# A change to a kernel

A Trainium2 kernel in Tile for eight cores. Each change is traced through the code before it is run; then its result is given, and at the end why.

## The inputs

From the reference program:

~~~python
kernel_name = 'mk_seq_postln_d1_jaxref_r8_caba97'
~~~

The reference program's inputs, by name, type and shape, before any split over the cores:

~~~text
L0_attn_x: bfloat16 [8, 256, 128]
L0_attn_gamma: bfloat16 [128]
L0_attn_beta: bfloat16 [128]
L0_attn_w_qkv: bfloat16 [384, 128]
L0_ffn_wq: bfloat16 [128, 128]
L0_ffn_wk: bfloat16 [32, 128]
L0_ffn_wv: bfloat16 [32, 128]
L0_ffn_wo: bfloat16 [128, 128]
L0_ffn_q_gain: bfloat16 [16]
L0_ffn_k_gain: bfloat16 [4]
L0_ffn_fc_s1: bfloat16 [8, 128, 64]
L0_ffn_fc_s2: bfloat16 [8, 512, 64]
L0_ffn_fc_mix: bfloat16 [8, 512, 128]
L0_ffn_fc_logits: bfloat16 [8]
L0_ffn_pj_s1: bfloat16 [8, 512, 64]
L0_ffn_pj_s2: bfloat16 [8, 128, 64]
L0_ffn_pj_mix: bfloat16 [8, 128, 512]
L0_ffn_pj_logits: bfloat16 [8]
~~~

## The kernel

This version passes the check below.

~~~python
import math
import ml_dtypes
import numpy as np
import concourse.bass as bass
from concourse import mybir
from concourse.libnrt import PhysicalAddress, get_dma_mask_from_physical
BF = mybir.dt.bfloat16
F32 = mybir.dt.float32
U32 = mybir.dt.uint32
ALU = mybir.AluOpType
ACT = mybir.ActivationFunctionType
AX = mybir.AxisListType
ET = mybir.EngineType
LN_EPS = 1e-5
EPS = 1e-6
ISQ8 = 8.0 ** -0.5
def input_shard_spec():
    return {"L0_attn_x": (("core_a", "core_b", "hbm"), None, None)}
def _consts():
    p = np.arange(128)
    maskj = (((p[:, None] // 8) % 4) == np.arange(4)[None, :]).astype(np.float64)
    t = np.arange(256, dtype=np.float32)
    inv = 1.0 / 10000.0 ** (np.arange(0, 8, 2, dtype=np.float32) / 8)
    fr = np.outer(t, inv).astype(np.float32)
    cos, sin = np.cos(fr), np.sin(fr)
    cs = np.concatenate([cos, cos, sin, sin], axis=1)
    cs = cs.reshape(2, 128, 16).transpose(1, 0, 2).reshape(128, 32)
    cf = np.concatenate([cs, maskj], axis=1).astype(np.float32)
    return np.ascontiguousarray(cf)
def _bc(ap, pos, n):
    u = ap.unsqueeze(pos)
    shape = list(u.shape)
    shape[pos] = n
    return u.broadcast_to(shape)
def kernel(tc, ins, outs):
    nc = tc.nc
    out = outs[0]
    x = ins["L0_attn_x"]
    V, S, G, T, SP = nc.vector, nc.scalar, nc.gpsimd, nc.tensor, nc.sync
    cf_d = nc.inline_tensor(_consts(), name="cf_const")
    with (
        tc.sbuf_pool(name="sb", bufs=1) as sb,
        tc.psum_pool(name="pm", bufs=1) as pm,
    ):
        uid = [0]
        def st(shape, dt=BF, name=None):
            uid[0] += 1
            return sb.tile(shape, dt, name=f"{name or 't'}_{uid[0]}")
        BUFS = {"sc": 4, "mid": 2, "w": 1, "po": 1}
        def pt_(tag, shape, dt=F32):
            uid[0] += 1
            return pm.tile(shape, dt, name=f"{tag}_{uid[0]}", tag=tag, bufs=BUFS[tag])
        cf = st([128, 36], F32, "cf")
        xall = st([128, 2, 128], BF, "x")
        xt = [xall[:, t] for t in range(2)]
        wqkv = st([128, 3, 128], BF, "wqkv")
        w2n = st([128, 128], BF, "w2n")
        w2kv = st([64, 128], BF, "w2kv")
        won = st([128, 128], BF, "won")
        gb = st([128, 2], BF, "gb")
        gains = st([128, 20], BF, "gains")
        lg = st([128, 2, 8], BF, "lg")
        ident = st([128, 128], BF, "ident")[:]
        causal = st([128, 128], BF, "causal")[:]
        maskf = cf[:, 32:36]
        ln_eps = st([128, 1], F32, "eps")
        vaug = [st([128, 16, 9], BF, f"va{t}") for t in range(2)]
        vaug2 = [st([128, 4, 9], BF, f"vb{t}") for t in range(2)]
        qp = [st([128, 20, 32], BF, f"qp{t}") for t in range(2)]
        names = ("fc", "pj")
        nin = {"fc": 2, "pj": 8}
        nt_in = {"fc": 1, "pj": 4}
        nt_out = {"fc": 4, "pj": 1}
        S1 = {n: st([128, nt_in[n], 128], BF, f"s1{n}") for n in names}
        S2 = {n: [st([128, nt_out[n], 128], BF, f"s2{n}") for _ in range(2)] for n in names}
        WM = {n: [st([128, nt_out[n], nin[n] * 64], BF, f"wm{n}") for _ in range(2)] for n in names}
        D = [st([128, 24, 64], BF, f"D{k}") for k in range(2)]
        mine = st([128, 2, 128], BF, "mine")
        every = st([128, 8, 2, 128], BF, "every")
        with tc.manual_schedule(engines={ET.PE, ET.Activation, ET.DVE, ET.Pool, ET.SP}):
            SP.dma_start(xall[:], x[0].rearrange("(t p) e -> p t e", p=128))
            SP.dma_start(wqkv[:], ins["L0_attn_w_qkv"].rearrange("(c p) e -> p c e", p=128))
            for i, n in enumerate(("L0_ffn_fc_logits", "L0_ffn_pj_logits")):
                SP.dma_start(lg[:, i, :], _bc(ins[n][:], 0, 128))
            SP.dma_start(cf[:], cf_d[:, :])
            S.dma_start(gb[:, 0:1], ins["L0_attn_gamma"][:].unsqueeze(1))
            S.dma_start(gb[:, 1:2], ins["L0_attn_beta"][:].unsqueeze(1))
            S.preload_act_table_set("natural_log_exp_and_others")
            G.memset(ident, 0.0)
            G.affine_select(out=ident, in_=ident, pattern=[[-1, 128]], compare_op=ALU.not_equal,
                            fill=1.0, base=0, channel_multiplier=1)
            G.dma_start(w2n[:], ins["L0_ffn_wq"][:, :])
            G.dma_start(w2kv[0:32, :], ins["L0_ffn_wk"][:, :])
            G.dma_start(w2kv[32:64, :], ins["L0_ffn_wv"][:, :])
            G.memset(causal, 1.0)
            G.affine_select(out=causal, in_=causal, pattern=[[1, 128]], compare_op=ALU.is_ge,
                            fill=0.0, base=0, channel_multiplier=-1)
            G.dma_start(gains[:, 0:16], _bc(ins["L0_ffn_q_gain"][:], 0, 128))
            G.dma_start(gains[:, 16:20], _bc(ins["L0_ffn_k_gain"][:], 0, 128))
            G.dma_start(won[:], ins["L0_ffn_wo"][:, :])
            V.memset(ln_eps[:], LN_EPS)
            for v in vaug + vaug2:
                V.memset(v[:], 1.0)
            for v in qp:
                V.memset(v[:], 0.0)
            for n in names:
                for k in range(2):
                    V.memset(S2[n][k][:], 0.0)
            mv1 = st([128, 2, 2], F32, "mv")
            bs1 = [st([128, 6], F32, "bs") for _ in range(2)]
            for t in range(2):
                V.bn_stats(bs1[t][:], xt[t])
            for t in range(2):
                V.bn_aggr(mv1[:, t], bs1[t][:])
            ln1 = st([128, 2], F32, "ln1")
            rs1 = st([128, 2], F32, "rs1")
            S.activation(ln1[:], mv1[:, :, 1], ACT.Ln, bias=ln_eps[:])
            S.activation(rs1[:], ln1[:], ACT.Exp, scale=-0.5)
            wT = st([128, 3, 128], BF, "wT")
            pw3 = pt_("w", [128, 3, 128], BF)
            for c in range(3):
                T.transpose(pw3[:, c, :], wqkv[:, c, :], ident)
            S.copy(wT[:], pw3[:])
            xn = [st([128, 128], BF, f"xn{t}") for t in range(2)]
            xnT = [st([128, 128], BF, f"xnT{t}") for t in range(2)]
            psx = [pt_("sc", [128, 128], BF) for _ in range(2)]
            for t in range(2):
                V.tensor_scalar(xn[t][:], xt[t], mv1[:, t, 0:1], rs1[:, t : t + 1], ALU.subtract, ALU.mult)
                T.transpose(psx[t][:], xn[t][:], ident)
            top = st([128, 2, 8], F32, "top")
            idx = st([128, 2, 8], U32, "idx")
            lgf = st([128, 2, 8], F32, "lgf")
            V.tensor_copy(lgf[:], lg[:])
            for t in range(2):
                V.tensor_scalar(xnT[t][:], psx[t][:], gb[:, 0:1], gb[:, 1:2], ALU.mult, ALU.add)
            for i in (1, 0):
                V.max(top[:, i, :], lgf[:, i, :])
            for i in (1, 0):
                V.max_index(idx[:, i, :], top[:, i, :], lgf[:, i, :])
            def vload(E, i, k):
                return E.value_load(idx[0:1, i, k : k + 1], min_val=0, max_val=7)
            def load_bank(i, k, r, parts):
                n = names[i]
                if "w" in parts:
                    SP.dma_start(
                        WM[n][k][:],
                        ins[f"L0_ffn_{n}_mix"][bass.ds(r, 1)].rearrange("b (t p) e -> p (b t) e", p=128),
                    )
                if "1" in parts:
                    SP.dma_start(
                        S1[n][:, :, bass.ts(k, 64)],
                        ins[f"L0_ffn_{n}_s1"][bass.ds(r, 1)].rearrange("b (t p) e -> p (b t) e", p=128),
                    )
                if "2" in parts:
                    s2v = ins[f"L0_ffn_{n}_s2"][bass.ds(r, 1)].rearrange("b (t a p) e -> a p (b t) e", a=2, p=64)
                    for a in range(2):
                        SP.dma_start(S2[n][k][64 * a : 64 * a + 64, :, bass.ts(a, 64)], s2v[a])
            rp = [vload(SP, 1, k) for k in range(2)]
            for k in range(2):
                load_bank(1, k, rp[k], "w")
            rf = [vload(SP, 0, k) for k in range(2)]
            for k in range(2):
                load_bank(0, k, rf[k], "w2")
            for k in range(2):
                load_bank(0, k, rf[k], "1")
            for k in range(2):
                load_bank(1, k, rp[k], "12")
            qbd = [st([128, 4, 128], BF, f"qbd{t}") for t in range(2)]
            kT = [st([128, 128], BF, f"kT{t}") for t in range(2)]
            pqa = [pt_("mid", [128, 2, 128]) for _ in range(2)]
            pqb = [pt_(("w", "po")[t], [128, 128]) for t in range(2)]
            pv_ = pt_("sc", [128, 2, 128])
            for t in range(2):
                T.matmul(pqa[t][:, 0, :], lhsT=wT[:, 0, :], rhs=xnT[t][:], start=True, stop=True)
                T.matmul(pqa[t][:, 1, :], lhsT=wT[:, 1, :], rhs=xnT[t][:], start=True, stop=True)
                T.matmul(pqb[t][:], lhsT=wT[:, 0, :], rhs=xnT[t][:], start=True, stop=True)
            for t in range(2):
                T.matmul(pv_[:, t, :], lhsT=xnT[t][:], rhs=wT[:, 2, :], start=True, stop=True)
            def qk_evac(t):
                V.tensor_tensor(qbd[t][:, 0:2], _bc(pqa[t][:, 0, :], 1, 2), _bc(maskf[:, 0:2], 2, 128), ALU.mult)
                for j in (2, 3):
                    S.activation(qbd[t][:, j, :], pqb[t][:], ACT.Copy, scale=maskf[:, j : j + 1])
                V.tensor_copy(kT[t][:], pqa[t][:, 1, :])
            def v_evac():
                for t in range(2):
                    V.tensor_copy(vaug[t][:, :, 0:8], pv_[:, t, :].rearrange("p (h d) -> p h d", d=8))
            qk2 = [st([128, 5, 128], BF, f"qk2{t}") for t in range(2)]
            q2 = [v[:, 0:4] for v in qk2]
            k2 = [v[:, 4] for v in qk2]
            x2T = [st([128, 128], BF, f"x2T{t}") for t in range(2)]
            po_all = pt_("po", [128, 2, 16, 9])
            half = [(0, 0, g) for g in range(4)] + [(1, 1, g) for g in range(4)] + [(1, 0, g) for g in range(4)]
            UN = [(a, t, kt, g) for a in range(2) for (t, kt, g) in half]
            sct, pt = {}, {}
            def score(n):
                a, t, kt, g = UN[n]
                K, q, k = ((32, qbd, kT), (8, q2, k2))[a]
                sct[n] = pt_("sc", [128, 4, 128])
                T.matmul(
                    sct[n][:], lhsT=k[kt][32 * g : 32 * g + K, :], rhs=q[t][32 * g : 32 * g + K, :, :],
                    start=True, stop=True, tile_position=(32 * g, 0),
                )
            def ex(n):
                pt[n] = st([128, 4, 128], BF, "p")
                S.activation(pt[n][:], sct[n][:], ACT.Exp, scale=ISQ8)
            def mask(n, E=V):
                if E is V:
                    V.tensor_tensor(pt[n][:], pt[n][:], _bc(causal, 1, 4), ALU.mult)
                else:
                    G.affine_select(
                        out=pt[n][:], in_=pt[n][:], pattern=[[0, 4], [1, 128]],
                        compare_op=ALU.is_ge, fill=0.0, base=0, channel_multiplier=-1,
                    )
            def pv(n):
                a, t, kt, g = UN[n]
                for j in range(4):
                    h = 4 * g + j
                    v = vaug2[kt][:, g, :] if a else vaug[kt][:, h, :]
                    ns = [n] if t == 0 else [n - 4, n]
                    for i, m in enumerate(ns):
                        mk = UN[m][2]
                        v = vaug2[mk][:, g, :] if a else vaug[mk][:, h, :]
                        T.matmul(
                            po_all[:, t, h, :], lhsT=pt[m][:, j, :], rhs=v,
                            start=(i == 0), stop=(i == len(ns) - 1),
                        )
            def norm(t):
                rc = st([128, 16], F32, "rc")
                V.reciprocal(rc[:], po_all[:, t, :, 8])
                o = st([128, 16, 8], BF, "o")
                V.tensor_tensor(o[:], po_all[:, t, :, 0:8], _bc(rc[:], 2, 8), ALU.mult)
                return o[:].rearrange("p h d -> p (h d)")
            wc = st([128, 352], BF, "wc")
            cx = {}
            cmean = st([128, 2], F32, "cm")
            def prep_wc_s():
                junk = st([128, 128], BF, "junk")
                for i, (w, n) in enumerate(((w2n, 128), (w2kv, 64))):
                    S.activation(junk[:n], w[:], ACT.Copy, scale=1.0 / 128, accum_out=cmean[:n, i : i + 1])
            def prep_wc_a():
                for i, (k, w, n) in enumerate((("q", w2n, 128), ("kv", w2kv, 64))):
                    cx[k] = st([128, 128], BF, "cw")
                    V.tensor_scalar(cx[k][:n], w[:], cmean[:n, i : i + 1], None, ALU.subtract)
            def prep_wc_b():
                pq = pt_("w", [128, 192], BF)
                T.transpose(pq[:, 0:128], cx["q"][:], ident)
                T.transpose(pq[:, 128:192], cx["kv"][:64], ident[:64, :64])
                cx["p"] = pq
            def prep_wc_c():
                pq = cx["p"]
                V.tensor_copy(
                    wc[:, 0:128].rearrange("p (j g d) -> p j g d", j=4, g=4),
                    pq[:, 0:128].rearrange("p (g j d) -> p j g d", j=4, g=4),
                )
                V.tensor_copy(wc[:, 128:160], pq[:, 128:160])
                V.tensor_copy(wc[:, 320:352], pq[:, 160:192])
            def prep_wc_r():
                wv_ = wc[:, 0:160].rearrange("p (s h d) -> p s h d", h=2, d=4)
                wr_ = wc[:, 160:320].rearrange("p (s h d) -> p s h d", h=2, d=4)
                G.tensor_copy(wr_[:, :, 0, :], wv_[:, :, 1, :])
                G.tensor_scalar(wr_[:, :, 1, :], wv_[:, :, 0, :], -1.0, None, ALU.mult)
            tab = [st([128, 2, 20, 8], F32, "tab") for _ in range(2)]
            gsg = st([128, 20], F32, "gsg")
            def prep_tab(t):
                if t == 0:
                    G.tensor_copy(
                        gsg[:, 0:16].rearrange("p (j g) -> p j g", j=4),
                        gains[:, 0:16].rearrange("p (g j) -> p j g", j=4),
                    )
                    G.tensor_copy(gsg[:, 16:20], gains[:, 16:20])
                for i in range(2):
                    G.tensor_tensor(
                        tab[t][:, i], _bc(gsg[:], 2, 8),
                        _bc(cf[:, t * 16 + i * 8 : t * 16 + i * 8 + 8], 1, 20), ALU.mult,
                    )
            cc_ = st([128, 3], F32, "cc")
            e2 = st([128, 2, 2], F32, "e2")
            def coef_a():
                V.tensor_tensor(e2[:], top[:, :, 0:2], _bc(top[:, :, 0], 2, 2), ALU.subtract)
                S.activation(e2[:], e2[:], ACT.Exp)
            def coef_b():
                sm = st([128, 2], F32, "sm")
                ii = st([128, 2], U32, "ii")
                V.tensor_reduce(sm[:], e2[:], AX.X, ALU.add)
                V.tensor_scalar(ii[:], idx[:, 0, 0:2], 1, None, ALU.bitwise_and)
                V.reciprocal(sm[:], sm[:])
                odd = st([128, 2], F32, "odd")
                ccol = st([128, 2], F32, "ccol")
                for k in range(2):
                    pk = slice(64 * k, 64 * k + 64)
                    V.tensor_tensor(ccol[pk, :], e2[pk, :, k], sm[pk, :], ALU.mult)
                    V.tensor_copy(odd[pk, 1:2], ii[pk, k : k + 1])
                V.tensor_tensor(cc_[:, 1:2], odd[:, 1:2], ccol[:, 0:1], ALU.mult)
                V.tensor_tensor(cc_[:, 0:1], ccol[:, 0:1], cc_[:, 1:2], ALU.subtract)
                V.tensor_copy(cc_[:, 2:3], ccol[:, 1:2])
            def evac(E, dst, src):
                (V.tensor_copy if E is V else S.copy)(dst, src)
            woT = st([128, 128], BF, "woT")
            A = [st([128, 128], BF, f"A{d}") for d in range(2)]
            T2f = st([128, 2, 512], BF, "T2f")
            Wfc = st([128, 512], BF, "Wfc")
            WoFc = st([128, 512], BF, "WoFc")
            s1T = st([128, 512], BF, "s1T")
            T2p = st([128, 8, 128], BF, "T2p")
            Wpj = st([128, 4, 128], BF, "Wpj")
            wp = {}
            def roll(k, h):
                if h == 0:
                    wp["r", k] = vload(G, 1, k)
                src = WM["pj"][k][:, 0].rearrange("p (d g) -> p g d", g=8)
                G.tensor_copy(D[k][:, bass.ds((16, 8)[h] - wp["r", k], 8), :], src)
            def wo_pe():
                wp["wo"] = pt_("w", [128, 128], BF)
                T.transpose(wp["wo"][:], won[:], ident)
            def a_pe():
                wp["a"] = pt_("w", [128, 128], BF)
                T.transpose(wp["a"][:], S1["fc"][:, 0, :], ident)
            def a_ev(E):
                for d in range(2):
                    V.tensor_scalar(A[d][:], wp["a"][:], cc_[:, d : d + 1], None, ALU.mult)
            def t2f_pe(g, ts=range(4)):
                if ts[0] == 0:
                    wp["t", g] = pt_("w", [128, 512])
                p2 = wp["t", g]
                for t in ts:
                    for k in range(2):
                        T.matmul(
                            p2[64 * k : 64 * k + 64, bass.ts(t, 128)],
                            lhsT=WM["fc"][k][:, t, :].rearrange("p (d g) -> p g d", g=2)[:, g, :],
                            rhs=S2["fc"][k][:, t, :], start=True, stop=True, tile_position=(0, 64 * k),
                        )
            def wfc_pe():
                wp["f"] = pt_("w", [128, 512])
                for d in range(2):
                    for g in range(2):
                        T.matmul(
                            wp["f"][64 * g : 64 * g + 64, :], lhsT=A[d][:, bass.ts(g, 64)],
                            rhs=T2f[:, (g + d) % 2, :], start=(d == 0), stop=(d == 1), tile_position=(0, 64 * g),
                        )
            def wofc_pe():
                wp["of"] = pt_("w", [128, 512])
                T.matmul(wp["of"][:], lhsT=won[:], rhs=Wfc[:], start=True, stop=True)
            def s1p_pe():
                wp["s1"] = pt_("w", [128, 512], BF)
                for t in range(4):
                    T.transpose(wp["s1"][:, bass.ts(t, 128)], S1["pj"][:, t, :], ident)
            def s1p_ev():
                V.tensor_scalar(s1T[:], wp["s1"][:], cc_[:, 2:3], None, ALU.mult)
            def t2p_pe(h):
                p2 = wp["p", h] = pt_("w", [128, 4, 128])
                for g in range(4):
                    for k in range(2):
                        T.matmul(
                            p2[64 * k : 64 * k + 64, g, :], lhsT=D[k][:, 8 + 4 * h + g, :],
                            rhs=S2["pj"][k][:, 0, :], start=True, stop=True, tile_position=(0, 64 * k),
                        )
            def wpj_pe():
                pw = wp["pj"] = pt_("w", [128, 4, 128])
                for g in range(8):
                    T.matmul(
                        pw[64 * (g % 2) : 64 * (g % 2) + 64, g // 2, :],
                        lhsT=s1T[:, bass.ts(g, 64)], rhs=T2p[:, g, :], start=True, stop=True,
                        tile_position=(0, 64 * (g % 2)),
                    )
            c = [dict(), dict()]
            def ch_T0(t):
                c[t]["ps"] = pt_("mid", [128, 128])
                T.matmul(c[t]["ps"][:], lhsT=xt[t], rhs=ident, start=True, stop=False)
            def ch_T1(t):
                T.matmul(c[t]["ps"][:], lhsT=c[t]["o"], rhs=ident, start=False, stop=True)
            def ch_y(t, E):
                yT = c[t]["yT"] = st([128, 128], BF, "yT")
                y = c[t]["y"] = st([128, 128], BF, "y")
                if E is V:
                    evac(V, yT[:], c[t]["ps"][:])
                V.tensor_tensor(y[:], c[t]["o"], xt[t], ALU.add)
                if E is not V:
                    evac(E, yT[:], c[t]["ps"][:])
                bs = st([128, 6], F32, "bs")
                mv = c[t]["mv"] = st([128, 2], F32, "mv")
                V.bn_stats(bs[:], y[:])
                V.bn_aggr(mv[:], bs[:])
            def ch_pp(t):
                c[t]["pa"] = pt_("mid", [128, 160])
                T.matmul(c[t]["pa"][:], lhsT=c[t]["yT"][:], rhs=wc[:, 0:160], start=True, stop=True)
                c[t]["pp"] = pt_("mid", [128, 352])
                T.matmul(c[t]["pp"][:], lhsT=c[t]["yT"][:], rhs=wc[:], start=True, stop=True)
            def ch_u(t):
                ms = c[t]["ms"] = st([128, 22], F32, "ms")
                u1 = c[t]["u1"] = st([128, 1], F32, "u1")
                v = c[t]["mv"][:, 1:2]
                V.tensor_scalar(u1[:], v, EPS * (1 + EPS), EPS * EPS * LN_EPS, ALU.mult, ALU.add)
                V.tensor_scalar(ms[:, 20:21], v, 1 - EPS * EPS, EPS * LN_EPS * (1 - EPS), ALU.mult, ALU.add)
                V.tensor_scalar(ms[:, 21:22], v, 1 - EPS * (1 + EPS), LN_EPS * (1 - EPS * EPS), ALU.mult, ALU.add)
            def p3(ap):
                return ap.rearrange("p (s d) -> p s d", d=8)
            def ch_sq(t):
                c[t]["sq"] = st([128, 20, 8], F32, "sq")
                S.activation(c[t]["sq"][:], p3(c[t]["pa"][:]), ACT.Square, scale=ISQ8)
            def ch_t1(t):
                c[t]["t1"] = st([128, 20, 8], F32, "t1")
                V.tensor_tensor(c[t]["t1"][:], p3(c[t]["pp"][:, 0:160]), tab[t][:, 0], ALU.mult)
            def ch_red(t):
                V.tensor_reduce(c[t]["ms"][:, 0:20], c[t]["sq"][:], AX.X, ALU.add)
            def ch_ln(t):
                rr = c[t]["rr"] = st([128, 22], F32, "rr")
                S.activation(rr[:], c[t]["ms"][:], ACT.Ln, bias=c[t]["u1"][:])
            def ch_exp(t):
                rr = c[t]["rr"]
                S.activation(rr[:], rr[:], ACT.Exp, scale=-0.5)
            def ch_t2(t):
                t2 = st([128, 20, 8], F32, "t2")
                V.tensor_tensor(t2[:], p3(c[t]["pp"][:, 160:320]), tab[t][:, 1], ALU.mult)
                V.tensor_tensor(c[t]["t1"][:], c[t]["t1"][:], t2[:], ALU.add)
            def ch_qp(t):
                V.tensor_tensor(qp[t][:, :, 0:8], c[t]["t1"][:], _bc(c[t]["rr"][:, 0:20], 2, 8), ALU.mult)
            def ch_vb(t):
                V.tensor_scalar(vaug2[t][:, :, 0:8], p3(c[t]["pp"][:, 320:352]),
                                c[t]["rr"][:, 20:21], None, ALU.mult)
            def ch_tr(t):
                p = c[t]["pt"] = pt_("mid", [128, 5, 128], BF)
                for s in (4, 0, 1, 2, 3):
                    T.transpose(p[:, s, :], qp[t][:, 4 * s : 4 * s + 4, :].rearrange("p a b -> p (a b)"), ident)
            def ch_ev(t):
                p = c[t]["pt"]
                V.tensor_copy(qk2[t][:], p[:])
            def x2_a(t):
                xx = c[t]["xx"] = st([128, 128], BF, "x2")
                V.tensor_scalar(xx[:], c[t]["y"][:], c[t]["mv"][:, 0:1], c[t]["rr"][:, 21:22],
                                ALU.subtract, ALU.mult)
            def x2_b(t):
                c[t]["px"] = pt_("w", [128, 128], BF)
                T.transpose(c[t]["px"][:], c[t]["xx"][:], ident)
            def x2_c(t):
                V.tensor_copy(x2T[t][:], c[t]["px"][:])
            f = [dict(), dict()]
            def f_T(t):
                f[t]["ps"] = pt_("w", [128, 128], BF)
                T.transpose(f[t]["ps"][:], f[t]["o"], ident)
                f[t]["yT"] = st([128, 128], BF, "y2T")
                V.tensor_copy(f[t]["yT"][:], f[t]["ps"][:])
            def f_h(t):
                yT = f[t]["yT"]
                if t:
                    pa, pb = pt_("sc", [128, 2, 128]), pt_("sc", [128, 2, 128])
                    f[t]["ph"] = (pa[:], pb[:])
                    dst = [pa[:, 0], pa[:, 1], pb[:, 0], pb[:, 1]]
                    f[t]["px"] = pt_("sc", [128, 128])
                    f[t]["pj"] = pt_("mid", [128, 128])
                else:
                    pa = pt_("mid", [128, 4, 128])
                    f[t]["ph"] = (pa[:],)
                    dst = [pa[:, i] for i in range(4)]
                    f[t]["px"] = pt_("mid", [128, 128])
                px = f[t]["px"]
                for i in range(4):
                    cs = bass.ts(i, 128)
                    T.matmul(dst[i], lhsT=Wfc[:, cs], rhs=x2T[t][:], start=True, stop=False)
                    T.matmul(dst[i], lhsT=WoFc[:, cs], rhs=yT[:], start=False, stop=True)
                T.matmul(px[:], lhsT=x2T[t][:], rhs=ident, start=True, stop=False)
                T.matmul(px[:], lhsT=yT[:], rhs=woT[:], start=False, stop=True)
            def f_r(t):
                ph, px = f[t]["ph"], f[t]["px"]
                hs = f[t]["hs"] = st([128, 4, 128], BF, "hs")
                hr = st([128, 4, 128], BF, "hr")
                n = 2 if t else 4
                V.tensor_scalar(hr[:, 0:n], ph[0], 0.0, None, ALU.max)
                V.tensor_tensor(hs[:, 0:n], hr[:, 0:n], hr[:, 0:n], ALU.mult)
                if t:
                    S.activation(hr[:, 2:4], ph[1], ACT.Relu)
                    S.activation(hs[:, 2:4], hr[:, 2:4], ACT.Square)
                ss = f[t]["ss"] = st([128, 1], F32, "ss")
                sqj = st([128, 128], F32, "sqj")
                x3 = f[t]["x3"] = st([128, 128], F32, "x3")
                S.activation(sqj[:], px[:], ACT.Square, accum_out=ss[:])
                S.copy(x3[:], px[:])
                V.tensor_scalar(ss[:], ss[:], 1.0 / 128, EPS, ALU.mult, ALU.add)
                V.reciprocal(ss[:], ss[:])
            def f_p(t):
                if t == 0:
                    f[t]["pj"] = pt_("mid", [128, 128])
                pj, hs = f[t]["pj"], f[t]["hs"]
                for i in range(4):
                    T.matmul(pj[:], lhsT=hs[:, i, :], rhs=Wpj[:, i, :], start=(i == 0), stop=(i == 3))
                x4 = f[t]["x4"] = st([128, 128], F32, "x4")
                V.scalar_tensor_tensor(x4[:], pj[:], f[t]["ss"][:], f[t]["x3"][:], ALU.mult, ALU.add)
                bs = st([128, 6], F32, "bs")
                mv = f[t]["mv"] = st([128, 2], F32, "mv")
                V.bn_stats(bs[:], x4[:])
                V.bn_aggr(mv[:], bs[:])
            def f_n(t):
                rs = st([128, 2], F32, "rs")
                mv = f[t]["mv"]
                S.activation(rs[:, 0:1], mv[:, 1:2], ACT.Ln, bias=ln_eps[:])
                S.activation(rs[:, 1:2], rs[:, 0:1], ACT.Exp, scale=-0.5)
                V.tensor_scalar(mine[:, t, :], f[t]["x4"][:], mv[:, 0:1], rs[:, 1:2], ALU.subtract, ALU.mult)
            prep_wc_s()
            prep_wc_a()
            qk_evac(0)
            qk_evac(1)
            v_evac()
            prep_wc_b()
            prep_wc_c()
            for n in range(4):
                score(n)
            prep_tab(0)
            prep_wc_r()
            coef_a()
            ch_T0(0)
            wo_pe()
            ex(0); ex(1)
            evac(V, woT[:], wp["wo"][:])
            mask(0); mask(1)
            score(4); score(5); pv(0); pv(1)
            ex(2); mask(2); ex(3); coef_b(); mask(3)
            score(6); score(7); pv(2); pv(3)
            ex(4); mask(4, G); ex(5); mask(5, G)
            c[0]["o"] = norm(0)
            score(8); score(9); ch_T1(0)
            ex(6); mask(6, G); ex(7); mask(7, G)
            prep_tab(1); roll(0, 0); roll(0, 1); roll(1, 0); roll(1, 1)
            ch_y(0, V)
            score(10); score(11)
            a_pe(); ch_pp(0)
            ex(8); ch_u(0); a_ev(V)
            ex(9); ch_sq(0); ch_t1(0); ch_red(0)
            pv(8); pv(9)
            ex(10); ch_ln(0); ch_t2(0); pv(10)
            t2f_pe(0)
            ex(11); ch_exp(0); evac(S, T2f[:, 0], wp["t", 0][:])
            ch_qp(0); ch_vb(0)
            pv(11); ch_T0(1)
            ch_tr(0)
            t2f_pe(1, (0, 1))
            c[1]["o"] = norm(1)
            ch_ev(0)
            ch_T1(1)
            ch_y(1, S)
            for n in range(12, 16):
                score(n)
            t2f_pe(1, (2, 3))
            evac(S, T2f[:, 1], wp["t", 1][:])
            ch_pp(1)
            ch_u(1)
            ex(12); mask(12); ch_sq(1); ch_t1(1)
            wfc_pe()
            ch_red(1)
            ex(13); ch_ln(1); mask(13); ch_t2(1)
            ex(14); ch_exp(1); mask(14)
            ch_qp(1); ch_vb(1)
            ex(15); pv(12); pv(13); mask(15); evac(S, Wfc[:], wp["f"][:])
            ch_tr(1)
            ch_ev(1)
            wofc_pe()
            pv(14); pv(15)
            for n in range(16, 20):
                score(n)
            evac(S, WoFc[:], wp["of"][:])
            f[0]["o"] = norm(0)
            x2_a(0); x2_b(0); x2_c(0)
            f_T(0)
            s1p_pe(); s1p_ev()
            ex(16); mask(16, G); ex(17); mask(17, G)
            score(20); score(21)
            f_h(0)
            x2_a(1)
            t2p_pe(0)
            evac(V, T2p[:, 0:4], wp["p", 0][:])
            ex(18); mask(18, G); ex(19); mask(19, G)
            score(22); score(23)
            t2p_pe(1)
            evac(V, T2p[:, 4:8], wp["p", 1][:])
            ex(20); ex(21); f_r(0)
            wpj_pe()
            evac(V, Wpj[:], wp["pj"][:])
            pv(20); pv(21)
            x2_b(1); x2_c(1)
            ex(22); pv(22); ex(23); pv(23)
            f[1]["o"] = norm(1)
            f_p(0)
            f_T(1)
            f_h(1)
            f_n(0)
            f_r(1)
            f_p(1)
            f_n(1)
        with tc.collective(replica_groups=[list(range(8))], shared_outs=[every[:]], sems=1) as cc:
            (recv,) = cc.sems
            for arm in tc.SwitchCoreId([ET.Pool, ET.SP, ET.Activation], n=512):
                rank = arm.logical % 8
                base = arm.pa.phys - arm.pa.pnc
                peers = {}
                for q in range(8):
                    pa = PhysicalAddress.from_phys(base + q, node_id=arm.pa.node_id)
                    peers[pa.to_logical() % 8] = pa
                if rank:
                    dst = peers[0]
                    mask = get_dma_mask_from_physical(arm.pa.phys, dst.phys)
                    cc.remote_dma(
                        every[:, rank], mine[:], remote_sem=recv, pid=dst.pnc,
                        routing_id=dst.rid, dma_engine_mask=mask,
                    )
                else:
                    inc = sum(
                        bin(get_dma_mask_from_physical(peers[r].phys, arm.pa.phys)).count("1")
                        for r in range(1, 8)
                    )
                    cc.wait_entry_barrier(synchronizes=[every[:]])
                    SP.dma_start(out[0].rearrange("(t p) e -> p t e", p=128), mine[:])
                    cc.wait_inc(recv, inc, acquire=[every[:]])
                    for t, E in enumerate((SP, S)):
                        E.dma_start(
                            out[1:8, 128 * t : 128 * t + 128, :].rearrange("r p e -> p r e"),
                            every[:, 1:8, t, :],
                        )
~~~

## The check

Each version is built for the chip and then run in the instruction-level simulator with its race detector on. The run must end, and the outputs must be finite and agree with the reference within bounds. A version can fail by a data race, a semaphore race, a deadlock, NaN or inf, wrong values, a read of memory that it has not written, or a refusal by the build. The simulator fills memory that was never written with NaN and refuses most reads of bytes that still belong to an earlier tile. Tile gives a tile its slot at its first write; tiles of one tag take their slots in the order in which the code first writes them, while other ready work may be reordered; a deadlock over slots is found when the kernel is built. The race detector takes semaphore waits and drains, with what follows from them, as order. Queue order serves between TensorE's matmuls and transposes, except in the row-tile case below; on another engine it does not order a compute instruction's write after an earlier compute instruction's read, whatever the distance. It also counts as data races, when nothing orders them, two engines on one PSUM bank and 32-partition quadrant, reads included; two matmuls from different row tiles of one tiling mode into one bank and quadrant; and two Pool instructions in which different Q7 cores both read or both write the same 16 partitions, the cores being counted from each operand's start partition. A wait on an engine's compute instruction covers its earlier compute instructions. Most reads of SBUF or PSUM bytes last written under another tensor's name are refused, padding included.

## Change 1, to the kernel above

~~~diff
--- before.py
+++ after.py
@@ -137,6 +137,8 @@
                 V.max(top[:, i, :], lgf[:, i, :])
             for i in (1, 0):
                 V.max_index(idx[:, i, :], top[:, i, :], lgf[:, i, :])
+            e2 = st([128, 2, 2], F32, "e2")
+            V.tensor_tensor(e2[:], top[:, :, 0:2], _bc(top[:, :, 0], 2, 2), ALU.subtract)
             def vload(E, i, k):
                 return E.value_load(idx[0:1, i, k : k + 1], min_val=0, max_val=7)
             def load_bank(i, k, r, parts):
@@ -274,10 +276,6 @@
                         _bc(cf[:, t * 16 + i * 8 : t * 16 + i * 8 + 8], 1, 20), ALU.mult,
                     )
             cc_ = st([128, 3], F32, "cc")
-            e2 = st([128, 2, 2], F32, "e2")
-            def coef_a():
-                V.tensor_tensor(e2[:], top[:, :, 0:2], _bc(top[:, :, 0], 2, 2), ALU.subtract)
-                S.activation(e2[:], e2[:], ACT.Exp)
             def coef_b():
                 sm = st([128, 2], F32, "sm")
                 ii = st([128, 2], U32, "ii")
@@ -495,6 +493,7 @@
                 S.activation(rs[:, 1:2], rs[:, 0:1], ACT.Exp, scale=-0.5)
                 V.tensor_scalar(mine[:, t, :], f[t]["x4"][:], mv[:, 0:1], rs[:, 1:2], ALU.subtract, ALU.mult)
             prep_wc_s()
+            S.activation(e2[:], e2[:], ACT.Exp)
             prep_wc_a()
             qk_evac(0)
             qk_evac(1)
@@ -505,14 +504,14 @@
                 score(n)
             prep_tab(0)
             prep_wc_r()
-            coef_a()
             ch_T0(0)
             wo_pe()
+            coef_b()
             ex(0); ex(1)
-            evac(V, woT[:], wp["wo"][:])
             mask(0); mask(1)
             score(4); score(5); pv(0); pv(1)
-            ex(2); mask(2); ex(3); coef_b(); mask(3)
+            ex(2); mask(2); ex(3); mask(3)
+            evac(V, woT[:], wp["wo"][:])
             score(6); score(7); pv(2); pv(3)
             ex(4); mask(4, G); ex(5); mask(5, G)
             c[0]["o"] = norm(0)
@@ -521,43 +520,44 @@
             prep_tab(1); roll(0, 0); roll(0, 1); roll(1, 0); roll(1, 1)
             ch_y(0, V)
             score(10); score(11)
-            a_pe(); ch_pp(0)
-            ex(8); ch_u(0); a_ev(V)
+            ch_pp(0)
+            ex(8); ch_u(0)
             ex(9); ch_sq(0); ch_t1(0); ch_red(0)
             pv(8); pv(9)
-            ex(10); ch_ln(0); ch_t2(0); pv(10)
+            ex(10); ch_ln(0); ch_t2(0); a_pe(); a_ev(V); pv(10)
             t2f_pe(0)
             ex(11); ch_exp(0); evac(S, T2f[:, 0], wp["t", 0][:])
-            ch_qp(0); ch_vb(0)
+            ch_qp(0)
             pv(11); ch_T0(1)
+            c[1]["o"] = norm(1)
             ch_tr(0)
+            ch_T1(1)
             t2f_pe(1, (0, 1))
-            c[1]["o"] = norm(1)
             ch_ev(0)
-            ch_T1(1)
+            ch_vb(0)
             ch_y(1, S)
+            ch_pp(1)
             for n in range(12, 16):
                 score(n)
             t2f_pe(1, (2, 3))
+            ch_u(1)
+            ch_sq(1); ch_t1(1); ch_red(1)
+            ex(12); ch_ln(1); ch_t2(1); mask(12)
+            ex(13); ch_exp(1); mask(13); ch_qp(1);
             evac(S, T2f[:, 1], wp["t", 1][:])
-            ch_pp(1)
-            ch_u(1)
-            ex(12); mask(12); ch_sq(1); ch_t1(1)
+            ex(14); mask(14); ch_vb(1); ex(15)
             wfc_pe()
-            ch_red(1)
-            ex(13); ch_ln(1); mask(13); ch_t2(1)
-            ex(14); ch_exp(1); mask(14)
-            ch_qp(1); ch_vb(1)
-            ex(15); pv(12); pv(13); mask(15); evac(S, Wfc[:], wp["f"][:])
             ch_tr(1)
             ch_ev(1)
-            wofc_pe()
-            pv(14); pv(15)
+            mask(15)
+            pv(12); pv(13); pv(14); pv(15)
             for n in range(16, 20):
                 score(n)
-            evac(S, WoFc[:], wp["of"][:])
+            evac(S, Wfc[:], wp["f"][:])
             f[0]["o"] = norm(0)
-            x2_a(0); x2_b(0); x2_c(0)
+            wofc_pe()
+            x2_a(0); evac(V, WoFc[:], wp["of"][:])
+            x2_b(0); x2_c(0)
             f_T(0)
             s1p_pe(); s1p_ev()
             ex(16); mask(16, G); ex(17); mask(17, G)
~~~

### Trace

1. The diff, hunk by hunk.
- Hunk 1: `e2` is created and its subtract issued on VectorE right after `V.max_index`. It touches `top` and `e2`.
- Hunk 2: the old `e2` and `coef_a` are removed.
- Hunk 3: the Exp on `e2` goes to ScalarE between `prep_wc_s()` and `prep_wc_a()`.
- Hunk 4: the `coef_a()` call goes; `coef_b()` moves before `ex(0)`; the `woT` copy moves after `mask(3)`. PSUM tag `w`.
- Hunk 5: `a_pe`/`a_ev` move after `ch_t2(0)`; `ch_vb(0)` moves after `ch_ev(0)`; `norm(1)` moves before `ch_tr(0)`, `ch_T1(1)` directly after it; the t=1 chain, `Wfc`, `wofc_pe` and the `WoFc` copy are reordered. Tags `w`, `mid`, `sc`, `po`.

2. Hunks 1 to 3. Does `e2` have its bytes before the first read? `V.max` writes `top[:, i, :]` for both i, all 8 columns, and the subtract reads columns 0:2 and 0 afterwards. `[128,2,2]` against `_bc(top[:, :, 0], 2, 2)`, also `[128,2,2]`, fits. The Exp comes later in the code, and `coef_b` reads `e2` only after that. The VectorE to ScalarE to VectorE dependences go through tile accesses, which Tile turns into semaphores. No remaining call names `coef_a`. `idx`, read by `coef_b`, is written well before. The operands are all SBUF fp32 or U32 as they were, so engine legality is unchanged in kind. This closes on `V.max(top[:, i, :], lgf[:, i, :])`.

3. Tag `w` has one slot: `BUFS = {"sc": 4, "mid": 2, "w": 1, "po": 1}`. The new sequence is `wo`, `a`, `t0`, `t1`, `f`, `of`, then `px`.
- `wo`: its reader is the VectorE copy after `mask(3)`. The next writer, `a_pe`, comes much later on TensorE. VectorE reaches that copy after masks 0 to 3, which need `ex(0)` to `ex(3)` and scores 0 to 3, all ahead of `a_pe`. No cycle.
- `a`: read by `a_ev(V)` after `ch_t2(0)`, whose inputs come from `ch_pp(0)`, ahead of `a_pe` on TensorE. `cc_` was filled by `coef_b`. Then `t2f_pe(0)` follows.
- `t0`: read on ScalarE after `ex(11)` and `ch_exp(0)`. The latter needs `ch_red(0)` and `ch_u(0)`, both earlier. `t2f_pe(1, (0, 1))` can take the slot once that copy ends.

These three hand over without a loop, provided the instructions between them proceed.

4. Tag `mid` has two slots, call them M0 and M1. First writes in code order, up to `pt(1)`: `pqa[0]`, `pqa[1]`, `ps(0)`, `pa(0)`, `pp(0)`, `ps(1)`, `pt(0)`, `pa(1)`, `pp(1)`, `pt(1)`. Hand run:
- `pqa[0]` in M0 and `pqa[1]` in M1; both are read by `qk_evac`.
- `ch_T0(0)`: `ps(0)` in M0. `ch_pp(0)`: `pa(0)` in M1. `ps(0)` is free after `ch_y(0, V)` copies `yT`, so `pp(0)` takes M0.
- `pa(0)` has one reader, `ch_sq(0)`. After it M1 is free, and `ch_T0(1)` writes `ps(1)` there.
- `pp(0)` has three readers: `ch_t1` (`pp[:, 0:160]`), `ch_t2` (`pp[:, 160:320]`) and `ch_vb` (`c[t]["pp"][:, 320:352]`).

The fourth trip, `pt(0)`, needs M0 or M1. Which is free at `ch_tr(0)`?

5. The old order had `ch_qp(0); ch_vb(0)` before `ch_tr(0)` and `ch_ev(0)`, so the last reader of `pp(0)` ran first and M0 came free. The new order is:
`ch_qp(0)` / `pv(11); ch_T0(1)` / `c[1]["o"] = norm(1)` / `ch_tr(0)` / `ch_T1(1)` / `t2f_pe(1, (0, 1))` / `ch_ev(0)` / `ch_vb(0)` / `ch_y(1, S)`.

M0 path: `ch_tr(0)` on TensorE waits for release of `pp(0)`, which needs `ch_vb(0)`. On VectorE `ch_vb(0)` stands behind `ch_ev(0)`, which does `V.tensor_copy(qk2[t][:], p[:])` with `p = c[t]["pt"]`, written by `ch_tr(0)`. That is a circle: `ch_tr(0)`, `ch_vb(0)`, `ch_ev(0)`, `ch_tr(0)`.

6. Can M1 open the circle? `ps(1)` is released only after `ch_T1(1)` completes the sum and `ch_y(1, S)` copies it. `ch_T1(1)` is on TensorE behind `ch_tr(0)`, and the `ch_y(1, S)` copy on ScalarE needs it. So M1 is held by an instruction queued behind the blocked transpose. Both slots are held at once, and whichever slot an allocator picks first does not matter.

7. Can reordering rescue it? `with tc.manual_schedule(engines={ET.PE, ET.Activation, ET.DVE, ET.Pool, ET.SP})` names every engine used here, which reads as each queue following the code. VectorE is strict FIFO in the Trainium skill's account of the engine queues, so a waiting `ch_ev(0)` does not let `ch_vb(0)` past. If the builder hoisted `ch_vb(0)`, which has its inputs by then, the circle would vanish; the printed code shows nothing that asks for this. The implementation of `manual_schedule` is not printed.

8. Remaining places, briefly.
- Does the t=1 chain repeat the pattern? `ch_vb(1)` stands after `mask(14)` and before `ch_tr(1)`, so `pp(1)` is released first. It does not.
- `sc`: `score(12)` to `score(15)` follow `ex(8)` to `ex(11)`, and `score(16)` to `score(19)` follow `ex(12)` to `ex(15)`. Four slots suffice.
- `po_all`: `norm(1)` follows `pv(11)` on the tile; `pv(12)` onward overwrite t=0 after `norm(0)` and share the bank with `norm(1)`'s read, a dependence within one tensor that Tile serializes.
- `Wfc` is copied before `wofc_pe`, and the `WoFc` copy on VectorE precedes `x2_b(0)`, the next user of `w`.
- `T2f[:, 1]` is copied before `wfc_pe`.

None of these adds a fault.

9. Weighing: the `mid` circle between `ch_tr(0)`, `ch_ev(0)` and `ch_vb(0)` holds whenever the queues follow code order, and it concerns slots, so it would be met at build time, before any value or race could be seen. The forecast is a deadlock over the two `mid` slots; the residual doubt is a builder that moves `ch_vb(0)` ahead.

Verdict before the run: it deadlocks (chance of passing: 10 in 100).

### Result

The version deadlocked.

~~~text
concourse.bass_interp.DeadlockException: Deadlock detected!
Tile mid_132_524 (needed by I-525, InstMatmult from kernel.py::421) is waiting for a slot of tag 'mid' of pool 'pm' (bufs=2); all of that tag's slots are held by mid_116_445, mid_129_518.
If the tiles on a line above must be live at the same time, raise bufs= for their tag or give some of them another tag.
Core 0, ins I-526, InstMatmult from kernel.py::421 deadlocked waiting for instruction I-525, InstMatmult from kernel.py::421 to start in instruction I-526
Core 0, ins I-527, InstMatmult from kernel.py::421 deadlocked waiting for instruction I-526, InstMatmult from kernel.py::421 to start in instruction I-527
Core 0, ins I-529, InstMatmult from kernel.py::421 deadlocked waiting for instruction I-528, InstMatmult from kernels/tile_own_0
~~~

## Trying a fix

Steps 5 and 6 found this circle. The waiting `mid_132_524` is `pt(0)`, first written by `ch_tr(0)` at I-525; holder `mid_116_445` is `pp(0)`, awaiting `ch_vb(0)` behind `ch_ev(0)`, and holder `mid_129_518` is `ps(1)`. The moved `ch_vb(0)` line must precede `ch_tr(0)`.

~~~diff
--- before.py
+++ after.py
@@ -531,9 +531,9 @@
             pv(11); ch_T0(1)
             c[1]["o"] = norm(1)
+            ch_vb(0)
             ch_tr(0)
             ch_T1(1)
             t2f_pe(1, (0, 1))
             ch_ev(0)
-            ch_vb(0)
             ch_y(1, S)
             ch_pp(1)
~~~

`ch_vb(0)` now waits only for work ahead of `ch_tr(0)`: `norm(1)` needs `pv(11)`, already queued. Its read frees `pp(0)` for `pt(0)`. Then `ch_ev(0)` frees a slot for `pa(1)`, and the `ch_y(1, S)` copy frees one for `pp(1)`. No tile or byte is added, and `ch_vb(1)` already precedes `ch_tr(1)`. The remaining risk is a fault in the reordered `w` or `sc` sequences that the deadlock hid; the recount finds none. Chance of passing: 93 in 100.

The patched version passed the check.

The run confirms that the moved line opens the circle and that no second fault was hidden, though not on a chip. The patch cures the fault for the check. It gives up the copy in `ch_ev(0)` ahead of `ch_vb(0)`; the rest of the change stays. "must precede `ch_tr(0)`" is too strong: the circle needs `ch_vb(0)` behind `ch_ev(0)`, so a place directly before `ch_ev(0)` would open it too, untested.

## Why change 1 failed

The deciding rule is the message's: a first write waits for a free slot of its tag, and `BUFS` sets `"mid": 2`. A slot comes free only after the last use of its tile, here its last reader. Before the change, `ch_qp(0); ch_vb(0)` stood ahead of `ch_tr(0)` and `ch_ev(0)`, so on VectorE the last read of `pp(0)` did not stand behind a read of the tile that waited for its slot.

On a chip. The build stops while the instructions are being ordered, so no program exists and nothing reaches a chip.

The trace in hindsight. The forecast was right. Steps 4 to 6 decided it, and they hold. Step 7 rested on a reading of `manual_schedule`, whose code is not printed; the result settles its doubt, since the builder did not hoist `ch_vb(0)` ahead of `ch_ev(0)`. The clearances in step 8 could not be tested by the failing version, which did not get past the deadlock. The patched version keeps those lines as the change wrote them, `ch_vb(1)` included, and passed the check.

To carry over. When instructions are reordered around a pool tag with few slots, and `manual_schedule` keeps the engines in code order, list the tiles live at each first write and check that at least one holder can be freed without that write: neither its last reader nor anything that reader needs may stand, on its engine, behind the waiting write or behind an instruction that needs it. Here `pp(0)` failed this through `ch_ev(0)` on VectorE, and `ps(1)` failed it through `ch_T1(1)` behind `ch_tr(0)` on TensorE; freeing `pp(0)` was enough.
